# A change to a kernel

A Trainium2 kernel in raw Bass. Each change is traced through the code before it is run; then its result is given, and at the end why.

## The inputs

From the reference program:

~~~python
kernel_name = 'mk_metaformer_d2_conv_nchw128_r2_895375'
~~~

The reference program's inputs, by name, type and shape:

~~~text
x: float32 [8, 64, 112, 112]
L0_conv_wq: float32 [32, 64]
L0_conv_wk: float32 [32, 64]
L0_conv_wv: float32 [32, 64]
L0_conv_wo: float32 [64, 32]
L0_conv_bn_gamma: float32 [64]
L0_conv_bn_beta: float32 [64]
L0_conv_bn_mean: float32 [64]
L0_conv_bn_var: float32 [64]
L0_ffn_router_w: float32 [64, 8]
L0_ffn_router_b: float32 [8]
L0_ffn_expert_w: float32 [8, 64, 64]
L0_ffn_expert_b: float32 [8, 64]
L1_conv_pos: float32 [1, 64, 8, 8]
L1_conv_W_in: float32 [64, 256]
L1_conv_conv_w: float32 [128, 4]
L1_conv_conv_b: float32 [128]
L1_conv_W_xproj: float32 [128, 36]
L1_conv_W_dt: float32 [4, 128]
L1_conv_b_dt: float32 [128]
L1_conv_A_log: float32 [128, 16]
L1_conv_Dp: float32 [128]
L1_conv_W_out: float32 [128, 64]
L1_ffn_gate_w: float32 [32, 64]
L1_ffn_gate_b: float32 [32]
L1_ffn_weight1: float32 [32, 65, 256]
L1_ffn_weight2: float32 [32, 257, 64]
~~~

## The kernel

This version passes the check below. Parts that the changes do not touch are left out, as marked.

~~~python
from contextlib import ExitStack
import concourse.bass as bass
from concourse import mybir
F32 = mybir.dt.float32
BF16 = mybir.dt.bfloat16
U32 = mybir.dt.uint32
ALU = mybir.AluOpType
ACT = mybir.ActivationFunctionType
AX = mybir.AxisListType
P = 128
C = 64
WIN = 7
WT = WIN * WIN
WP = 64
NE = 8
WS = 8
ST = WS * WS
CONV = 4
NS = 16
RK = 4
DI = 128
EC = 32
HID = 256
TOPK = 8
BANK = 512
SLOTS = 2
RESET = 1.0e15
BIG = 1.0e30
UNIT = 16
TILES = 2 * UNIT
RA = 4
RH = 8
RC = 8
SMALL = 21
TAKEN = -3.0e38
def banks(n):
    return [(a, min(a + BANK, n)) for a in range(0, n, BANK)]
def program(nc, x, wq, wk, wv, wo, gamma, beta, mean, var, router_w, router_b, expert_w, expert_b,
            pos, w_in, conv_w, conv_b, w_xproj, w_dt, b_dt, a_log, d_skip, w_out,
            gate_w, gate_b, weight1, weight2, out, x2, x3, logits, tokens):
    B, _, H, W = x.shape
    HW = H * W
    NP = B // 2
    TA = WIN * W
    NWA = W // WIN
    SA = H // WIN
    TB = WS * W
    NWB = W // WS
    SB = H // WS
    NCH = TB // P
    def pairs(t):
        return t.rearrange("(k i) c h w -> k (i c) (h w)", i=2)
    x_v, out_v = pairs(x), pairs(out)
    with ExitStack() as top:
        def sbuf(name, shape, dt=F32, on=top):
            return on.enter_context(nc.sbuf_tensor(name, shape, dt))
        def psum(name, shape, dt=F32, on=top):
            return on.enter_context(nc.psum_tensor(name, shape, dt))
        phase_sems = []
        def new_sem(name, turn=0):
            handle = nc.alloc_semaphore(name=name)
            phase_sems.append(handle)
            if turn:
                nc.sync.sem_inc(handle, turn)
            return handle
        def end_phase():
            nc.clear_and_free_semaphores(phase_sems)
            phase_sems.clear()
            nc.all_engine_barrier()
        def new_sems(name, n=SLOTS, turn=0):
            return [new_sem(f"{name}{i}", turn) for i in range(n)]
        ident = sbuf("ident", [P, P])
        ident_bf = sbuf("ident_bf", [P, P], BF16)
        center = sbuf("center", [P, P])
        average = sbuf("average", [P, P])
        pos_t = sbuf("pos_t", [P, ST])
# ... lines 77 to 106 left out
        with ExitStack() as st:
# ... lines 108 to 118 left out
            taps = sbuf("taps", [P, DI, CONV], on=st)
            pq = psum("pq", [P, BANK], on=st)
            pv = psum("pv", [P, BANK], on=st)
            pd = psum("pd", [P, BANK], on=st)
            zeroed = new_sem("setup_zeroed")
            loaded = new_sem("setup_loaded")
# ... lines 125 to 158 left out
            with nc.Block() as block:
                @block.sync
                def _(sp):
                    sp.wait_ge(zeroed, 7)
                    for dst, src in loads:
                        with nc.allow_non_contiguous_dma(reason="small weights, once"):
                            sp.dma_start(dst, src).then_inc(loaded, 16)
                    sp.wait_ge(loaded, 16 * len(loads))
                @block.gpsimd
                def _(pool):
                    g = nc.gpsimd
                    n = [0]
                    def link(ins):
                        n[0] += 1
                        ins.then_inc(masks, 1)
                        pool.wait_ge(masks, n[0])
                    def mark(t, pattern, base=0):
                        link(g.affine_select(out=t, in_=t, compare_op=ALU.not_equal, fill=1.0, base=base,
                                             pattern=pattern, channel_multiplier=1))
# ... lines 178 to 188 left out
                    link(g.iota(rank8[:], pattern=[[-1, NE]], base=NE, channel_multiplier=0,
                                allow_small_or_imprecise_dtypes=True))
                @block.scalar
                def _(act):
                    act.wait_ge(zeroed, 10)
                    act.wait_ge(loaded, 16 * len(loads))
                    nc.scalar.activation(inv_row[:], bn_row[:, 3, :], ACT.Ln, bias=eps_bn[:]).then_inc(acts, 1)
                    act.wait_ge(acts, 1)
                    nc.scalar.activation(inv_row[:], inv_row[:], ACT.Exp, scale=-0.5).then_inc(acts, 1)
                    nc.scalar.activation(decay[:], decay[:], ACT.Exp).then_inc(acts, 1)
                @block.tensor
                def _(pe):
                    pe.wait_ge(loaded, 16 * len(loads))
                    nc.tensor.matmul(pq[:, 0:C], wq2[:].rearrange("m i c -> m (i c)"), wk_t[:],
                                     start=True, stop=True).then_inc(prods, 1)
                    nc.tensor.matmul(pv[:, 0:C], wv2[:].rearrange("m i c -> m (i c)"), wo_t[:],
                                     start=True, stop=True).then_inc(prods, 1)
                    nc.tensor.matmul(pd[:, 0:DI], wx4[:], wdt[:], start=True, stop=True).then_inc(prods, 1)
                @block.vector
                def _(dve):
# ... lines 209 to 219 left out
                    def link(ins):
                        n[0] += 1
                        ins.then_inc(dves, 1)
                        dve.wait_ge(dves, n[0])
                    link(v.tensor_tensor(center[:], ident[:], average[:], ALU.subtract))
                    link(v.tensor_tensor(inv_row[:], inv_row[:], bn_row[:, 0, :], ALU.mult))
                    link(v.tensor_tensor(tmp_row[:], inv_row[:], bn_row[:, 2, :], ALU.mult))
# ... lines 227 to 247 left out
        def phase_a():
            HALF = SA // SLOTS
            with ExitStack() as st:
                def sb(name, shape, dt=F32):
                    return [sbuf(f"{name}{i}", shape, dt, st) for i in range(SLOTS)]
                xt = sb("a_x", [P, TA])
                sq = sb("a_sq", [P, TA])
                xw = sb("a_xw", [P, NWA, WP])
                ts = sb("a_t", [P, NWA, WP])
# ... lines 257 to 260 left out
                sm = sb("a_sm", [P, NWA])
                x1 = sb("a_x1", [P, TA])
                xn = sb("a_xn", [P, TA])
                xd = [sbuf(f"a_xd{i}", [P, TA], F32, st) for i in range(2 * SLOTS)]
                xg = [sbuf(f"a_xg{i}", [P, TA], F32, st) for i in range(4 * SLOTS)]
                res = sb("a_res", [P, TA])
                lg = sb("a_lg", [W, 2 * WIN, NE])
                ex = sb("a_ex", [W, 2 * WIN, NE])
# ... lines 269 to 272 left out
                g3 = sb("a_g3", [W, WIN, 48], BF16)
                gt = sb("a_gt", [48, TA], BF16)
                pa = [psum(f"a_pa{i}", [P, 2 * BANK], F32, st) for i in range(SLOTS)]
                pb = [psum(f"a_pb{i}", [P, 2 * BANK], F32, st) for i in range(SLOTS)]
                def sems(name, turn=1):
                    return new_sems("a_" + name, SLOTS, turn)
# ... lines 279 to 294 left out
                def win(t):
                    return t[:].rearrange("p (r w c) -> p r w c", r=WIN, c=WIN)
                def by_win(t):
                    return t[:, :, 0:WT].rearrange("p w (r c) -> p r w c", r=WIN)
                T = NP * HALF
                def halves(eng, half):
                    half(0, 1, None, None)
                    with eng.Fori(1, T) as it:
                        half(1, it, 0, it)
                        half(0, it + 1, 1, it)
                    half(1, T, 0, T)
                    half(None, None, 1, T)
                with nc.Block() as block:
                    @block.sync
                    def _(sp):
                        def load(s, k, j, it):
                            sp.wait_ge(x1_ready[s], it)
                            sp.dma_start(xt[s][:], x_v[k, :, bass.ds((j * SLOTS + s) * TA, TA)]).then_inc(x_loaded[s], 16)
                        def store(s, it):
                            sp.wait_ge(res_ready[s], it + 1)
                            sp.dma_start(x2[:, bass.ds(((it - 1) * SLOTS + s) * TA, TA)], res[s][:]).then_inc(stored[s], 16)
                        def copies(s, it):
                            sp.wait_ge(xn_ready[s], it + 1)
                            for i in range(2):
                                src = xn[s][C * i:C * i + C, :]
                                for e in range(2):
                                    sp.dma_start(xd[2 * s + i][C * e:C * e + C, :], src).then_inc(copied[s], 16)
# ... lines 322 to 337 left out
                        copies(0, T)
                        store(1, T - 1)
                        copies(1, T)
                        store(0, T)
                        store(1, T)
                        for s in range(SLOTS):
                            sp.wait_ge(stored[s], 16 * (T + 1))
                    @block.gpsimd
                    def _(pool):
                        for s in range(SLOTS):
                            nc.gpsimd.memset(xw[s][:], 0.0).then_inc(pads_zero, 1)
                            nc.gpsimd.memset(pr[s][:], 0.0).then_inc(pads_zero, 1)
                    @block.scalar
                    def _(act):
                        a = nc.scalar.activation
                        def half(s, it, m, im):
                            if m is not None:
                                act.wait_ge(small[m], SMALL * im + 3)
                                a(ex[m][:], lg[m][:], ACT.Exp).then_inc(expl_ready[m], 1)
                            if s is not None:
                                act.wait_ge(xc_ready[s], it + 1)
                                a(sq[s][:], pa[s][:, 0:TA], ACT.Square).then_inc(sq_ready[s], 1)
                                act.wait_ge(var_ready[s], it + 1)
                                a(sq[s][:], pb[s][:, 0:TA], ACT.Ln, bias=eps_6[:]).then_inc(ln_ready[s], 1)
                                act.wait_ge(ln_ready[s], it + 1)
                                a(sq[s][:], sq[s][:], ACT.Exp, scale=-0.5).then_inc(rstd_ready[s], 1)
                                act.wait_ge(t_ready[s], it + 1)
                                a(ts[s][:].rearrange("p w t -> p (w t)"), pb[s][:, 0:NWA * WP], ACT.Copy).then_inc(ts_ready[s], 1)
                            if m is not None:
                                act.wait_ge(gtr_ready[m], im + 1)
                                a(gt[m][:].rearrange("g (r w) -> g r w", r=WIN),
                                  pb[m][0:48, 0:WIN * P].rearrange("g (r w) -> g r w", r=WIN)[:, :, 0:W], ACT.Copy).then_inc(gt_ready[m], 1)
                            if s is not None:
                                act.wait_ge(sub_ready[s], it + 1)
                                a(pr[s][:, :, 0:WT], pr[s][:, :, 0:WT], ACT.Exp).then_inc(exp_ready[s], 1)
                                act.wait_ge(tr_ready[s], it + 1)
                                a(pt[s][:].rearrange("p w t -> p (w t)"), pb[s][:, 0:NWA * WP], ACT.Copy).then_inc(pt_ready[s], 1)
                                act.wait_ge(xc2_ready[s], it + 1)
                                a(sq[s][:], pa[s][:, 0:TA], ACT.Square).then_inc(sq2_ready[s], 1)
                                act.wait_ge(var2_ready[s], it + 1)
                                a(sq[s][:], pb[s][:, 0:TA], ACT.Ln, bias=eps_bn[:]).then_inc(ln2_ready[s], 1)
                                act.wait_ge(ln2_ready[s], it + 1)
                                a(sq[s][:], sq[s][:], ACT.Exp, scale=-0.5).then_inc(rstd2_ready[s], 1)
                        nc.scalar.preload_act_table_set("natural_log_exp_and_others")
                        act.wait_ge(pads_zero, 2 * SLOTS)
                        halves(act, half)
                    @block.vector
                    def _(dve):
                        v = nc.vector
                        shape = [W, 2 * WIN, NE]
                        rank = rank8[0:W, :].unsqueeze(1).broadcast_to(shape)
                        bias = b_router[0:W, :].unsqueeze(1).broadcast_to(shape)
                        def half(s, it, m, im):
                            if s is not None:
                                score = pa[s][:].rearrange("p (w t) -> p w t", t=WP)[:, :, 0:WT]
                                row_max = mx[s][:].unsqueeze(2).broadcast_to([P, NWA, WT])
                            if m is not None:
                                wide = g1[m][:].unsqueeze(2).broadcast_to(shape)
                            def part(n):
                                return g3[m][:, :, 16 * n:16 * n + 16]
                            def rows(t):
                                return t[:].rearrange("p (r i) e -> p r (i e)", i=2)
                            def chain(n):
                                dve.wait_ge(small[m], SMALL * im + n)
                            def experts(lo, hi):
                                for x in range(lo, hi):
                                    if x == 0:
                                        dve.wait_ge(copied[m], 64 * im + 32)
                                    dve.wait_ge(gate_ready[m], NE * im + x + 1)
                                    if x >= 4:
                                        dve.wait_ge(moe_ready[m], NE // 2 * im + x // 2 - 1)
                                    v.tensor_tensor(xg[4 * m + x % 4][:], xd[2 * m + x % 2][:], pb[m][:, 0:TA], ALU.mult).then_inc(xg_ready[m], 1)
                            if m is not None:
                                dve.wait_ge(rout_ready[m], im + 1)
                                v.tensor_tensor(lg[m][:], pa[m][0:W, 0:2 * WIN * NE].rearrange("p (r e) -> p r e", e=NE), bias,
                                                ALU.add).then_inc(small[m], 1)
                                chain(1)
                                v.tensor_reduce(g1[m][:], lg[m][:], AX.X, ALU.max).then_inc(small[m], 1)
                                chain(2)
                                v.tensor_tensor(lg[m][:], lg[m][:], wide, ALU.subtract).then_inc(small[m], 1)
                                chain(3)
                                v.scalar_tensor_tensor(cd[m][:], lg[m][:], 0.0, rank, ALU.is_ge, ALU.mult).then_inc(small[m], 1)
                                chain(4)
                                v.tensor_reduce(g1[m][:], cd[m][:], AX.X, ALU.max).then_inc(small[m], 1)
                                chain(5)
                                v.tensor_tensor(o1[m][:], cd[m][:], wide, ALU.is_equal).then_inc(small[m], 1)
                                dve.wait_ge(expl_ready[m], im + 1)
                                chain(6)
                                v.scalar_tensor_tensor(lg[m][:], o1[m][:], -BIG, lg[m][:], ALU.mult, ALU.add).then_inc(small[m], 1)
                                chain(7)
                                v.tensor_reduce(g1[m][:], lg[m][:], AX.X, ALU.max).then_inc(small[m], 1)
                                chain(8)
                                v.tensor_tensor(cd[m][:], lg[m][:], wide, ALU.is_ge).then_inc(small[m], 1)
                                chain(9)
                                v.tensor_tensor(cd[m][:], cd[m][:], rank, ALU.mult).then_inc(small[m], 1)
                                chain(10)
                                v.tensor_reduce(g1[m][:], cd[m][:], AX.X, ALU.max).then_inc(small[m], 1)
                                chain(11)
                                v.tensor_tensor(o2[m][:], cd[m][:], wide, ALU.is_equal).then_inc(small[m], 1)
                                chain(12)
                                v.tensor_tensor(o1[m][:], o1[m][:], o2[m][:], ALU.add).then_inc(small[m], 1)
                                chain(13)
                                v.tensor_tensor(o1[m][:], o1[m][:], ex[m][:], ALU.mult).then_inc(small[m], 1)
                                chain(14)
                                v.tensor_reduce(g1[m][:], o1[m][:], AX.X, ALU.add).then_inc(small[m], 1)
                                chain(15)
                                v.reciprocal(g1[m][:], g1[m][:]).then_inc(small[m], 1)
                            if s is not None:
                                dve.wait_ge(rstd_ready[s], it + 1)
                                for side in range(2):
                                    ws = slice(side * (NWA // 2), (side + 1) * (NWA // 2))
                                    v.tensor_tensor(by_win(xw[s][:, side::2, :]), win(pa[s][:, 0:TA])[:, :, ws], win(sq[s])[:, :, ws],
                                                    ALU.mult).then_inc(xw_ready[s], 1)
                            if m is not None:
                                chain(16)
                                v.tensor_tensor(o1[m][:], o1[m][:], wide, ALU.mult).then_inc(small[m], 1)
                                chain(17)
                                v.tensor_copy(part(0), rows(o1[m])).then_inc(small[m], 1)
                                chain(18)
                                v.tensor_tensor(rows(cd[m]), rows(o1[m]), part(0), ALU.subtract).then_inc(small[m], 1)
                                chain(19)
                                v.tensor_copy(part(1), rows(cd[m])).then_inc(small[m], 1)
                                chain(20)
                                v.tensor_tensor(part(2), rows(cd[m]), part(1), ALU.subtract).then_inc(small[m], 1)
                                experts(0, 1)
                            if s is not None:
                                dve.wait_ge(score_ready[s], it + 1)
                                v.tensor_reduce(mx[s][:], score, AX.X, ALU.max).then_inc(max_ready[s], 1)
                            if m is not None:
                                experts(1, 2)
                            if s is not None:
                                dve.wait_ge(max_ready[s], it + 1)
                                v.tensor_tensor(pr[s][:, :, 0:WT], score, row_max, ALU.subtract).then_inc(sub_ready[s], 1)
                            if m is not None:
                                experts(2, 3)
                            if s is not None:
                                dve.wait_ge(exp_ready[s], it + 1)
                                v.tensor_reduce(sm[s][:], pr[s][:, :, 0:WT], AX.X, ALU.add).then_inc(sum_ready[s], 1)
                                dve.wait_ge(sum_ready[s], it + 1)
                                v.reciprocal(mx[s][:], sm[s][:]).then_inc(rec_ready[s], 1)
                                dve.wait_ge(rec_ready[s], it + 1)
                                v.tensor_tensor(pr[s][:, :, 0:WT], pr[s][:, :, 0:WT], row_max, ALU.mult).then_inc(prob_ready[s], 1)
                            if m is not None:
                                experts(3, 4)
                            if s is not None:
                                dve.wait_ge(v_ready[s], it + 1)
                                v.tensor_tensor(vw[s][:], pa[s][:, 0:NWA * WP].rearrange("p (w t) -> p w t", t=P),
                                                shift[:].unsqueeze(1).broadcast_to([P, NWA // 2, P]), ALU.add).then_inc(vw_ready[s], 1)
                            if m is not None:
                                experts(4, 6)
                            if s is not None:
                                dve.wait_ge(o_ready[s], it + 1)
                                v.tensor_tensor(win(x1[s]), by_win(pb[s][:].rearrange("p (w t) -> p w t", t=WP)), win(xt[s]),
                                                ALU.add).then_inc(x1_ready[s], 1)
                            if m is not None:
                                experts(6, 8)
                            if s is not None:
                                dve.wait_ge(rstd2_ready[s], it + 1)
                                v.tensor_tensor(xn[s][:], pa[s][:, 0:TA], sq[s][:], ALU.mult).then_inc(xn_ready[s], 1)
                            if m is not None:
                                dve.wait_ge(acc_ready[m], im + 1)
                                dve.wait_ge(stored[m], 16 * im)
                                v.tensor_tensor(res[m][:], pa[m][:, 0:TA], x1[m][:], ALU.add).then_inc(res_ready[m], 1)
                        dve.wait_ge(pads_zero, 2 * SLOTS)
                        halves(dve, half)
                    @block.tensor
                    def _(pe):
                        mm = nc.tensor.matmul
                        def strip(dst, weight, src):
                            for a, b in banks(TA):
                                last = mm(dst[:, a:b], weight, src[:, a:b], start=True, stop=True)
                            return last
                        def half(s, it, m, im):
                            def spread_gate(x):
                                for a, b in banks(TA):
                                    last = mm(pb[m][:, a:b], pick[:, NE // 2 * (x % 2) + x // 2, :], gt[m][:, a:b], start=True, stop=True)
                                last.then_inc(gate_ready[m], 1)
                            def experts(lo, hi):
                                for x in range(lo, hi):
                                    pe.wait_ge(xg_ready[m], NE * im + x + 1)
                                    if x < NE - 1:
                                        spread_gate(x + 1)
                                    if x % 2 == 0:
                                        continue
                                    for a, b in banks(TA):
                                        for i in range(2):
                                            last = mm(pa[m][C * i:C * i + C, a:b], w_exp[:, x // 2, :], xg[4 * m + (x - 1) % 4 + i][:, a:b],
                                                      start=(x == 1), stop=False)
                                    last.then_inc(moe_ready[m], 1)
                            if s is not None:
                                pe.wait_ge(x_loaded[s], 16 * it + 16)
                                pe.wait_ge(res_ready[s], it)
                                strip(pa[s], center[:], xt[s]).then_inc(xc_ready[s], 1)
                                pe.wait_ge(sq_ready[s], it + 1)
                                strip(pb[s], average[:], sq[s]).then_inc(var_ready[s], 1)
                                pe.wait_ge(xw_ready[s], 2 * it + 2)
                                for a, b in banks(NWA * WP):
                                    last = mm(pb[s][:, a:b], w_qk[:], xw[s][:].rearrange("p w t -> p (w t)")[:, a:b],
                                              start=True, stop=True)
                                last.then_inc(t_ready[s], 1)
                            if m is not None:
                                pe.wait_ge(small[m], SMALL * im + SMALL)
                                for r in range(WIN):
                                    last = mm(pb[m][0:48, r * P:r * P + W], g3[m][:, r, :], ident_bf[0:W, 0:W],
                                              start=True, stop=True)
                                last.then_inc(gtr_ready[m], 1)
                                pe.wait_ge(gt_ready[m], im + 1)
                                spread_gate(0)
                            if s is not None:
                                pe.wait_ge(pads_zero, 2 * SLOTS)
                                pe.wait_ge(ts_ready[s], it + 1)
                                for w in range(NWA):
                                    for i in range(2):
                                        r = slice(C * i, C * i + C)
                                        last = mm(pa[s][r, w * WP:w * WP + WT], ts[s][r, w, :], xw[s][r, w, 0:WT],
                                                  start=True, stop=True)
                                last.then_inc(score_ready[s], 1)
                            if m is not None:
                                experts(0, 2)
                            if s is not None:
                                pe.wait_ge(sub_ready[s], it + 1)
                                for w in range(NWA // 2):
                                    last = mm(pa[s][:, w * P:(w + 1) * P], xw[s][:, 2 * w:2 * w + 2, :].rearrange("p w t -> p (w t)"),
                                              w_vo[:], start=True, stop=True)
                                last.then_inc(v_ready[s], 1)
                            if m is not None:
                                experts(2, 3)
                            if s is not None:
                                pe.wait_ge(prob_ready[s], it + 1)
                                for w in range(NWA // 2):
                                    last = nc.tensor.transpose(pb[s][:, w * P:(w + 1) * P],
                                                               pr[s][:, 2 * w:2 * w + 2, :].rearrange("p w t -> p (w t)"), ident[:])
                                last.then_inc(tr_ready[s], 1)
                            if m is not None:
                                experts(3, 5)
                            if s is not None:
                                pe.wait_ge(pads_zero, 2 * SLOTS)
                                pe.wait_ge(pt_ready[s], it + 1)
                                pe.wait_ge(vw_ready[s], it + 1)
                                for w in range(NWA):
                                    side, q = w // (NWA // 2), w % (NWA // 2)
                                    h = slice(WP * side, WP * side + WP)
                                    for i in range(2):
                                        last = mm(pb[s][C * i:C * i + C, w * WP:w * WP + WT], vw[s][h, q, C * i:C * i + C],
                                                  pt[s][h, q, WP * i:WP * i + WT], start=True, stop=True)
                                last.then_inc(o_ready[s], 1)
                            if m is not None:
                                experts(5, 6)
                            if s is not None:
                                pe.wait_ge(x1_ready[s], it + 1)
                                strip(pa[s], center[:], x1[s]).then_inc(xc2_ready[s], 1)
                            if m is not None:
                                experts(6, 7)
                            if s is not None:
                                pe.wait_ge(sq2_ready[s], it + 1)
                                strip(pb[s], average[:], sq[s]).then_inc(var2_ready[s], 1)
                            if m is not None:
                                experts(7, 8)
                                for n in range(3):
                                    for a, b in banks(TA):
                                        last = mm(pa[m][:, a:b], b_exp3[:, n, :], gt[m][:, a:b], start=False, stop=(n == 2))
                                last.then_inc(acc_ready[m], 1)
                            if s is not None:
                                pe.wait_ge(xn_ready[s], it + 1)
                                for r in range(WIN):
                                    last = mm(pa[s][0:W, r * 2 * NE:(r + 1) * 2 * NE], xn[s][:, r * W:(r + 1) * W], w_router[:],
                                              start=True, stop=True)
                                last.then_inc(rout_ready[s], 1)
                        pe.wait_ge(pads_zero, 2 * SLOTS)
                        halves(pe, half)
        def phase_b():
            N = NP * SB
            HH = UNIT
            START = ("xc", "var", "conv", "z", "pre", "xp")
            EVEN = ("xc", "var", "conv", "pre", "xp", "z", "out")
            ODD = ("xc2", "var2", "conv", "pre", "xp", "z", "lgp", "tok")
            FINAL = ("out", "xc2", "var2", "lgp", "tok")
            NEXT = ("conv", "pre", "xp", "z")
            FIRST_TURN = [(0, n) for n in EVEN if n != "out"] + [(1, n) for n in NEXT]
            TURN = [(0, n) for n in EVEN] + [(1, n) for n in ODD]
            LAST_TURN = [(0, n) for n in NEXT + ("out",)] + [(1, n) for n in ("xc2", "var2", "lgp", "tok")]
            MIDDLE, FIRST, ALMOST, LAST = "middle", "first", "almost", "last"
            HALF = TB // 2
            SL = NWB * (CONV - 1 + ST)
            assert N >= 4
            def spot(i, name, it, kind):
                if kind == FIRST:
                    return len(START) + FIRST_TURN.index((i, name))
                if kind == LAST:
                    return len(START) + len(FIRST_TURN) + len(TURN) * (N - 2) + LAST_TURN.index((i, name))
                return len(TURN) * it + (len(START) + len(FIRST_TURN) - 2 * len(TURN) + TURN.index((i, name)))
            def spot_final(name):
                return len(START) + len(FIRST_TURN) + len(TURN) * (N - 2) + len(LAST_TURN) + FINAL.index(name)
            rows_d = nc.dram_tensor("d_rows", [2, 2 * NS, TB], F32, kind="Internal").ap()
            dt_d = nc.dram_tensor("d_dt", [2, P, TB], F32, kind="Internal").ap()
            dtu_d = nc.dram_tensor("d_dtu", [2, P, TB], F32, kind="Internal").ap()
            with ExitStack() as st:
                def sb(name, shape, dt=F32):
                    return sbuf("b_" + name, shape, dt, st)
                def ring(name, n):
                    return [sb(f"{name}{i}", [P, TB]) for i in range(n)]
                def sem(name, turn=1):
                    return new_sem("b_" + name, turn)
                def sems(name, n=2, turn=1):
                    return [sem(f"{name}{i}", turn) for i in range(n)]
                xt = sb("x", [P, TB])
                xr = sb("xr", [P, TB])
                sq = sb("sq", [P, TB])
                xc = sb("xc", [P, TB])
                seq = [sb(f"seq{i}", [P, NWB, CONV - 1 + ST]) for i in range(2)]
                x3s = sb("x3s", [P, TB])
                sq2 = sb("sq2", [P, TB])
                xl = sb("xl", [P, TB])
                lg = sb("lg", [2 * EC, TB])
                tok = sb("tok", [P, TB])
                gate = ring("gate", 2)
                yz = ring("yz", 2)
                u = ring("u", 2)
                dtb = sb("dt", [P, TB])
                soft = sb("soft", [P, TB])
                rows = [sb(f"rows{i}", [4 * NS, TB]) for i in range(2)]
                dts = ring("dts", 4)
                dus = ring("dus", 4)
                bt = ring("bt", 2)
                ct = ring("ct", 2)
                hh = ring("h", HH)
                aa = psum("b_a", [P, 2 * BANK], F32, st)
                bb = psum("b_b", [P, 2 * BANK], F32, st)
                ww = psum("b_w", [P, 2 * BANK], F32, st)
                yy = psum("b_y", [P, 2 * BANK], F32, st)
                pads_zero, aa_zero = sem("pads", 0), sem("aa0", 0)
                x_loaded, xr_loaded, shifted = (sem(n, v) for n, v in (("loaded", 0), ("xrl", 0), ("shifted", 0)))
                x3_stored, lg_stored, tok_stored = sem("x3st", 16), sem("lgst", 16), sem("tokst", 32)
                rows_stored, dt_stored, dtu_stored = ([sem(f"{n}{i}", 16 * i) for i in range(2)] for n in ("rowst", "dtst", "dtust"))
                dts_in, dus_in = (sems(n, 4, 16) for n in ("dtsin", "dusin"))
                bt_in, ct_in = (sems(n, 2, 48) for n in ("btin", "ctin"))
                made, moved = sem("made"), sem("moved")
                sq_ready, rstd_ready, xn_ready, seq_ready = (sem(n) for n in ("sq", "rstd", "xn", "seq"))
                abs_ready, e_ready, l_ready, dt_ready, dtu_ready = (sem(n) for n in ("abs", "e", "l", "dt", "dtu"))
                skip_ready, yz_ready, gate_ready = (sem(n) for n in ("skip", "yz", "gate"))
                a_done, h_done = (sem(n, 2 * TILES) for n in ("a", "h"))
                b_done, hc_done = sem("b", TILES - 8), sem("hc", TILES)
                pb_done, bt_spread, folded = (sem(n, 8) for n in ("pb", "spread", "fold"))
                sq2_ready, rstd2_ready, xl_ready = (sem(n) for n in ("sq2", "rstd2", "xl"))
                nc.all_engine_barrier()
                def win(t):
                    return t[:, 0:TB].rearrange("p (r w c) -> p r w c", r=WS, c=WS)
                def seqs(t):
                    return t[:, 0:TB].rearrange("p (w r c) -> p r w c", r=WS, c=WS)
                def half(t, k):
                    return t[:, HALF * k:HALF * k + HALF]
                def bank(t, k):
                    return t[:, BANK * k:BANK * k + HALF]
                def steps(t):
                    return t.rearrange("p (w t) -> p w t", t=ST)[:, :, 1:ST]
                tokens_v = tokens.rearrange("(i r p) c -> i p r c", i=2, p=P)
                def unit_no(i, it):
                    return it * 2 + i
                def tile_no(i, t, it):
                    return it * TILES + (UNIT * i + t + 1)
                def row_no(i, row, it):
                    return it * 8 + (4 * i + row + 1)
                def half_no(i, t, k, it):
                    return it * (2 * TILES) + (2 * UNIT * i + 2 * t + k + 1)
                def b_no(i, t, it):
                    return it * (TILES - 8) + ((UNIT - 4) * i + t - t // 4)
                def turns(unit):
                    def run(eng):
                        for i in range(2):
                            unit(i, 1, FIRST)
                        with eng.Fori(2, N - 1) as it:
                            for i in range(2):
                                unit(i, it, MIDDLE)
                        for it, kind in ((N - 1, ALMOST), (N, LAST)):
                            for i in range(2):
                                unit(i, it, kind)
                    return run
                with nc.Block() as block:
                    @block.sync
                    def _(sp):
                        def load_dts(b, par):
                            src = dt_d[par, 32 * b:32 * b + 32, :].unsqueeze(1).broadcast_to([32, 4, TB])
                            sp.dma_start(dts[b][:], src).then_inc(dts_in[b], 16)
                        def load_dus(b, par):
                            src = dtu_d[par, 32 * b:32 * b + 32, :].unsqueeze(1).broadcast_to([32, 4, TB])
                            sp.dma_start(dus[b][:], src).then_inc(dus_in[b], 16)
                        def load_bt(m, par):
                            src = rows_d[par, 4 * m:4 * m + 4, :].unsqueeze(0).broadcast_to([32, 4, TB])
                            sp.dma_start(bt[m % 2][:], src).then_inc(bt_in[m % 2], 16)
                        def load_ct(m, par):
                            src = rows_d[par, NS + 4 * m:NS + 4 * m + 4, :].unsqueeze(0).broadcast_to([32, 4, TB])
                            sp.dma_start(ct[m % 2][:], src).then_inc(ct_in[m % 2], 16)
                        def shift_seq(o):
                            sp.wait_ge(seq_ready, 2 * o + 1)
                            for i in range(2):
                                flat = seq[i][:].rearrange("p w t -> p (w t)")
                                sp.dma_start(flat[C * (1 - i):C * (1 - i) + C, 0:SL - 2],
                                             flat[C * i:C * i + C, 2:SL]).then_inc(shifted, 16)
                        def store_rows(par):
                            sp.dma_start(rows_d[par, :, :], rows[par][0:2 * NS, :]).then_inc(rows_stored[par], 16)
                        def store_dt(par, o):
                            sp.wait_ge(dt_ready, o)
                            sp.dma_start(dt_d[par, :, :], dtb[:]).then_inc(dt_stored[par], 16)
                        def store_dtu(par, o):
                            sp.wait_ge(dtu_ready, o)
                            sp.dma_start(dtu_d[par, :, :], soft[:]).then_inc(dtu_stored[par], 16)
                        def store_tokens(p):
                            for i in range(2):
                                sp.dma_start(tokens_v[i, :, bass.ds(p * NCH, NCH), :],
                                             tok[:].rearrange("p (n i c) -> p n i c", i=2, c=C)[:, :, i, :]).then_inc(tok_stored, 16)
                        def unit(i, it, kind):
# ... lines 749 to 753 left out
                            if i == 1 and kind in (FIRST, MIDDLE):
                                sp.dma_start(xt[:], x2[:, bass.ds((it + 1) * TB, TB)]).then_inc(x_loaded, 16)
                            if i == 0 and kind != FIRST:
                                sp.dma_start(xr[:], x2[:, bass.ds((it - 2) * TB, TB)]).then_inc(xr_loaded, 16)
# ... lines 758 to 795 left out
                            if i == 1 and kind != FIRST:
# ... lines 797 to 799 left out
                                store_tokens(it - 2)
                        sp.dma_start(xt[:], x2[:, 0:TB]).then_inc(x_loaded, 16)
                        sp.wait_ge(made, START.index("xc") + 2)
                        sp.dma_start(xt[:], x2[:, TB:2 * TB]).then_inc(x_loaded, 16)
                        shift_seq(1)
                        store_dt(0, 2)
# ... lines 806 to 830 left out
                        def products(j, o):
                            pool.wait_ge(l_ready, o)
                            nc.gpsimd.tensor_tensor(dtb[:], dtb[:], soft[:], ALU.add).then_inc(dt_ready, 1)
                            pool.wait_ge(dt_ready, o)
                            nc.gpsimd.tensor_tensor(soft[:], dtb[:], u[j][:], ALU.mult).then_inc(dtu_ready, 1)
                        def norm(c, o):
                            pool.wait_ge(rstd_ready, o + 1)
                            pool.wait_ge(moved, c + 2)
                            nc.gpsimd.tensor_tensor(xc[:], xc[:], sq[:], ALU.mult).then_inc(xn_ready, 1)
                        def final_norm(c, q):
                            pool.wait_ge(rstd2_ready, q + 1)
                            pool.wait_ge(moved, c + 2)
                            nc.gpsimd.tensor_tensor(xl[:], xl[:], sq2[:], ALU.mult).then_inc(xl_ready, 1)
# ... lines 844 to 856 left out
                        def inputs(i, m, it):
                            if m == 0:
                                pool.wait_ge(dus_in[0], 16 * unit_no(i, it))
                            pool.wait_ge(bt_in[m % 2], it * 64 + (32 * i + 16 * (m // 2)))
                            pool.wait_ge(folded, row_no(i, m, it) - 4)
                            nc.gpsimd.tensor_tensor(hh[4 * m][:], dus[0][:], bt[m % 2][:], ALU.mult).then_inc(pb_done, 1)
# ... lines 863 to 894 left out
                        def move(c, dst, func=ACT.Copy, rows=P, **more):
                            act.wait_ge(made, c + 2)
                            a(dst, ww[0:rows, 0:TB], func, **more).then_inc(moved, 1)
                        def softplus_start(c):
                            act.wait_ge(made, c + 2)
                            a(soft[:], ww[:, 0:TB], ACT.Abs, bias=dt_bias[:]).then_inc(abs_ready, 1)
                            a(dtb[:], ww[:, 0:TB], ACT.Relu, bias=dt_bias[:]).then_inc(moved, 1)
                        def softplus_end(o):
                            act.wait_ge(abs_ready, o)
                            a(soft[:], soft[:], ACT.Exp, scale=-1.0).then_inc(e_ready, 1)
                            act.wait_ge(e_ready, o)
                            a(soft[:], soft[:], ACT.Ln, bias=one_col[:]).then_inc(l_ready, 1)
                        def norm_start(c, o):
                            act.wait_ge(seq_ready, 2 * o - 1)
                            act.wait_ge(made, c + 2)
                            a(sq[:], ww[:, 0:TB], ACT.Square).then_inc(sq_ready, 1)
                            a(xc[:], ww[:, 0:TB], ACT.Copy).then_inc(moved, 1)
                        def norm_end(c):
                            act.wait_ge(made, c + 2)
                            a(sq[:], ww[:, 0:TB], ACT.Ln, bias=eps_6[:]).then_inc(moved, 1)
                            act.wait_ge(moved, c + 2)
                            a(sq[:], sq[:], ACT.Exp, scale=-0.5).then_inc(rstd_ready, 1)
                        def final_start(c, o):
                            act.wait_ge(xl_ready, o)
                            act.wait_ge(made, c + 2)
                            a(sq2[:], ww[:, 0:TB], ACT.Square).then_inc(sq2_ready, 1)
                            a(xl[:], ww[:, 0:TB], ACT.Copy).then_inc(moved, 1)
                        def final_end(c):
                            act.wait_ge(made, c + 2)
                            a(sq2[:], ww[:, 0:TB], ACT.Ln, bias=eps_bn[:]).then_inc(moved, 1)
                            act.wait_ge(moved, c + 2)
                            a(sq2[:], sq2[:], ACT.Exp, scale=-0.5).then_inc(rstd2_ready, 1)
# ... lines 927 to 997 left out
                        def inputs(t, i, it):
                            if t < 4:
                                dve.wait_ge(dus_in[t], 16 * unit_no(i, it))
                            if t % 4 == 1:
                                dve.wait_ge(bt_spread, row_no(i, t // 4, it))
                                dve.wait_ge(folded, row_no(i, t // 4, it) - 4)
                            v.tensor_tensor(hh[t][:], dus[t % 4][:], bb[:, 0:TB], ALU.mult).then_inc(b_done, 1)
                        def scan(t, i, it):
                            if t % 4:
                                dve.wait_ge(b_done, b_no(i, t, it))
                            else:
                                dve.wait_ge(pb_done, row_no(i, t // 4, it))
                            for k in range(2):
                                dve.wait_ge(a_done, half_no(i, t, k, it))
                                v.tensor_tensor_scan(half(hh[t], k), bank(aa, k), half(hh[t], k), 0.0,
                                                     ALU.mult, ALU.add).then_inc(h_done, 1)
                        def scan_before(t, i, it):
                            if t:
                                scan(t - 1, i, it)
                            elif i:
                                scan(UNIT - 1, 0, it)
                            else:
                                scan(UNIT - 1, 1, it - 1)
                        def gated(j, row, o):
                            dve.wait_ge(folded, row)
                            dve.wait_ge(gate_ready, o)
                            v.tensor_tensor(yz[j][:], yy[:, 0:TB], gate[j][:], ALU.mult).then_inc(yz_ready, 1)
                        def residual(c, q):
                            dve.wait_ge(made, c + 2)
                            dve.wait_ge(x3_stored, 16 * q)
                            dve.wait_ge(xr_loaded, 16 * q)
                            v.tensor_tensor(win(x3s), seqs(ww), win(xr), ALU.add).then_inc(moved, 1)
# ... lines 1030 to 1045 left out
                    def _(pe):
                        mm = nc.tensor.matmul
                        def strip(c, weight, src, rows=slice(0, P)):
                            pe.wait_ge(moved, c + 1)
                            for lo, hi in banks(TB):
                                last = mm(ww[rows, lo:hi], weight, src[:, lo:hi], start=True, stop=True)
                            last.then_inc(made, 1)
                        def windows(c, src, weights, shifts):
                            pe.wait_ge(moved, c + 1)
                            for lo, hi in banks(TB):
                                for n, (weight, shift) in enumerate(zip(weights, shifts)):
                                    last = mm(ww[:, lo:hi], weight, src[:, lo // ST:hi // ST, shift:shift + ST],
                                              start=(n == 0), stop=(n == len(weights) - 1))
                            last.then_inc(made, 1)
                        def conv(c, i, o):
                            pe.wait_ge(shifted, 32 * o)
                            windows(c, seq[i], [w_conv[:, i, k, :] for k in range(CONV // 2)], range(CONV // 2))
                        def gate_in(c, i):
                            windows(c, seq[i], [w_z[:, i, :]], [CONV - 1])
                        def norm_start(c, o):
                            pe.wait_ge(x_loaded, 16 * o)
                            strip(c, center[:], xt)
                        def norm_end(c, o):
                            pe.wait_ge(sq_ready, o + 1)
                            strip(c, average[:], sq)
                        def skip_start(i, o):
                            pe.wait_ge(yz_ready, o - 1)
                            for lo, hi in banks(TB):
                                last = mm(yy[:, lo:hi], skip[:], u[i][:, lo:hi], start=True, stop=False)
                            last.then_inc(skip_ready, 1)
                        def spread_row(row, i, it):
                            pe.wait_ge(b_done, b_no(i, 4 * row - 1, it) if row else b_no(i, UNIT - 1, it) - (UNIT - 4))
                            for k, (lo, hi) in enumerate(banks(TB)):
                                q = slice(2 * NS * k, 2 * NS * k + NS)
                                last = mm(bb[:, lo:hi], spread_b[q, row, :], rows[i][q, lo:hi], start=True, stop=True)
                            last.then_inc(bt_spread, 1)
                        def fold_row(row, done):
                            pe.wait_ge(hc_done, done)
                            for lo, hi in banks(TB):
                                for b in range(4):
                                    last = mm(yy[32 * b:32 * b + 32, lo:hi], fold[:], hh[4 * row + b][:, lo:hi],
                                              start=False, stop=(row == 3))
                            last.then_inc(folded, 1)
                        def out_proj(c, o):
                            pe.wait_ge(yz_ready, o)
                            pe.wait_ge(moved, c + 1)
                            for lo, hi in banks(TB):
                                for i in range(2):
                                    last = mm(ww[C * i:C * i + C, lo:hi], w_out_t[:], yz[i][:, lo:hi], start=True, stop=True)
                            last.then_inc(made, 1)
                        def final_start(c):
                            strip(c, center[:], x3s)
                        def final_end(c, q):
                            pe.wait_ge(sq2_ready, q + 1)
                            strip(c, average[:], sq2)
                        def final_products(c, q):
                            pe.wait_ge(xl_ready, q + 1)
                            strip(c, w_gate[:], xl, rows=slice(0, 2 * EC))
                        def transposes(c):
                            pe.wait_ge(moved, c + 1)
                            for n in range(NCH):
                                last = nc.tensor.transpose(ww[:, n * P:(n + 1) * P], xl[:, n * P:(n + 1) * P], ident[:])
                            last.then_inc(made, 1)
# ... lines 1109 to 1161 left out
        def phase_c():
            IMG = min(4, B)
            R = IMG * EC
            CK = TB if HW // TB % 2 == 0 else TB // 2
            NK = HW // CK
            with ExitStack() as st:
                def sb(name, shape, dt=F32):
                    return sbuf("c_" + name, shape, dt, st)
                def sem(name, turn=0):
                    return new_sem("c_" + name, turn)
# ... lines 1172 to 1192 left out
                ys = [sb(f"y{i}", [P, CK]) for i in range(2)]
                pt = psum("c_pt", [P, BANK], F32, st)
                ph = psum("c_ph", [P, BANK], F32, st)
                po = psum("c_po", [P, BANK], F32, st)
                pr = psum("c_pr", [P, BANK], F32, st)
                py = [psum(f"c_py{i}", [P, 2 * BANK], F32, st) for i in range(2)]
                w_loaded, l_loaded, zeroed, top_ready, neg_ready, exp_ready, e8_ready = (
                    sem(n) for n in ("wl", "ll", "zero", "top", "neg", "exp", "e8"))
# ... lines 1201 to 1206 left out
                DV = 6 + TOPK
                for tile in range(B // IMG):
# ... lines 1209 to 1214 left out
                    with nc.Block() as block:
# ... lines 1216 to 1243 left out
                        def _(pool):
                            pool.wait_ge(idx_ready, tile + 1)
                            for n in range(TOPK):
                                nc.gpsimd.indirect_dma_start(out=rows[:, n, :], out_offset=None, in_=tokens,
                                                             in_offset=bass.IndirectOffsetOnAxis(ap=idx[:, n:n + 1], axis=0)).then_inc(gathered, 16)
                        @block.scalar
                        def _(act):
                            a = nc.scalar.activation
                            act.wait_ge(neg_ready, tile + 1)
                            a(gt[:], lt[:], ACT.Exp, bias=neg[:], accum_out=tot[:]).then_inc(exp_ready, 1)
                            a(p8[:], top[:], ACT.Exp, bias=neg[:]).then_inc(e8_ready, 1)
                            act.wait_ge(h_ready, tile + 1)
                            a(hid[:].rearrange("p e b -> p (e b)"), ph[:, 0:2 * EC * IMG], ACT.Gelu).then_inc(gelu_ready, 1)
# ... lines 1257 to 1271 left out
                            def link(ins):
                                n[0] += 1
                                ins.then_inc(chain, 1)
                                dve.wait_ge(chain, n[0])
# ... lines 1276 to 1307 left out
                        def _(pe):
                            mm = nc.tensor.matmul
                            pe.wait_ge(chain, DV * (tile + 1))
                            nc.tensor.transpose(pt[0:C, 0:R], pool_t[:], ident[0:R, 0:R]).then_inc(tr_ready, 1)
# ... lines 1312 to 1314 left out
                            for x in range(EC):
                                for h in range(2):
                                    at = (2 * x + h) * IMG
                                    last = mm(ph[:, at:at + IMG], w1[:, x, h * P:(h + 1) * P], by_expert[:, x, :], start=True, stop=True)
                            last.then_inc(h_ready, 1)
                            pe.wait_ge(gelu_ready, tile + 1)
                            for x in range(EC):
                                dst = po[0:C, x * IMG:(x + 1) * IMG]
                                for h in range(2):
                                    mm(dst, w2[:, x, h, :], hid[:, 2 * x + h, :], start=(h == 0), stop=False)
                                last = mm(dst, w2b[:, x, :], ones[:], start=False, stop=True)
                            last.then_inc(o_ready, 1)
                            pe.wait_ge(ot_ready, tile + 1)
# ... lines 1328 to 1330 left out
                            for kk, turn in turns:
                                with pe.Fori(0, turn) as j:
                                    done = j + (tile * per + kk * half + 1)
                                    for s in range(2):
                                        pe.wait_ge(y_ready[s], done)
                                        for a, b in banks(CK):
                                            last = mm(py[s][:, a:b], mix[:, kk, :], gt[:, bass.ds((j * 2 + s) * CK + a, b - a)],
                                                      start=True, stop=True)
                                        last.then_inc(y_prod[s], 1)
        end_phase()
# ... lines 1341 to 1346 left out
_INS = ['x', 'L0_conv_wq', 'L0_conv_wk', 'L0_conv_wv', 'L0_conv_wo', 'L0_conv_bn_gamma', 'L0_conv_bn_beta',
# ... lines 1348 to 1351 left out
def kernel(**inputs):
# ... lines 1353 to 1357 left out
    args = [nc.dram_tensor(f"in_{name}", arrays[f"in_{name}"].shape, F32, kind="ExternalInput").ap() for name in _INS]
    b, c, h, w = arrays["in_x"].shape
    out = nc.dram_tensor("out", [b, c, h, w], F32, kind="ExternalOutput").ap()
    x2 = nc.dram_tensor("x2", [2 * c, b // 2 * h * w], F32, kind="Internal").ap()
    x3 = nc.dram_tensor("x3", [2 * c, b // 2 * h * w], F32, kind="Internal").ap()
    logits = nc.dram_tensor("logits", [2 * EC, b // 2 * h * w], F32, kind="Internal").ap()
    tokens = nc.dram_tensor("tokens", [b * h * w, C], F32, kind="Internal").ap()
# ... lines 1365 to 1368 left out
~~~

## The check

Each version is built for the chip and then run in the instruction-level simulator with its race detector on. The run must end, and the outputs must be finite and agree with the reference within bounds. A version can fail by a data race, a semaphore race, a deadlock, NaN or inf, wrong values, a read of memory that it has not written, or a refusal by the build. The simulator fills memory that was never written with NaN and refuses most reads of bytes that still belong to an earlier tile.

## Change 1, to the kernel above

~~~diff
--- before.py
+++ after.py
@@ -530,6 +530,9 @@
                                 strip(pa[s], center[:], xt[s]).then_inc(xc_ready[s], 1)
                                 pe.wait_ge(sq_ready[s], it + 1)
                                 strip(pb[s], average[:], sq[s]).then_inc(var_ready[s], 1)
+                                if m is not None:
+                                    for n in range(3):
+                                        mm(pb[m][:, 0:BANK], center[:], xt[s][:, 0:BANK], start=True, stop=True)
                                 pe.wait_ge(xw_ready[s], 2 * it + 2)
                                 for a, b in banks(NWA * WP):
                                     last = mm(pb[s][:, a:b], w_qk[:], xw[s][:].rearrange("p w t -> p (w t)")[:, a:b],
~~~

### Trace

1. The diff has one hunk, in phase A's TensorE `half`. After `strip(pb[s], average[:], sq[s]).then_inc(var_ready[s], 1)`, when both `s` and `m` are set, three matmuls write `pb[m][:, 0:BANK]` (first bank of the other slot's tile, 128 partitions, 512 fp32) from `center` and `xt[s][:, 0:BANK]`. They have no waits and no increments.

2. Calls that run them: `half(1, it, 0, it)` writes `pb[0]`, `half(0, it + 1, 1, it)` writes `pb[1]`, and `half(1, T, 0, T)` writes `pb[0]`. `half(0, 1, None, None)` and `half(None, None, 1, T)` skip them. In the first two forms slot m ran its s-part in the call just before, with turn number equal to `im`.

3. Legality. The output is one bank of fp32 in PSUM and both operands are fp32 SBUF. With W = 128 (from the kernel name), TA = 896, so `0:512` lies inside `xt[s]`. This is the same shape as the first piece of `strip(pa[s], center[:], xt[s])`. No space is added.

4. Earlier accessors of `pb[m]`. The last ones, from the previous half where m was s:
- DVE reads `pb[s]` for `x1` and increments `x1_ready`; PE waited `x1_ready[s] >= it + 1`.
- PE writes var2 with `strip(pb[s], average[:], sq[s])`.
- ACT reads `a(sq[s][:], pb[s][:, 0:TA], ACT.Ln, bias=eps_bn[:])`.
Can the new write overtake the Ln read? The chain is `ln2_ready`, then Exp and `rstd2_ready`, then DVE's `xn` and `xn_ready`, then `pe.wait_ge(xn_ready[s], it + 1)` at the end of that PE half. That wait precedes the new matmuls in PE's stream, so the read is complete. Older `experts` reads of `pb[m]` were covered by the `xg_ready` waits.

5. Later accessors of `pb[m]`. The next is PE's `mm(pb[m][0:48, r * P:r * P + W], g3..., start=True)`. The Trainium skill, "TensorE: Matmul & The Clock Gate", states that matmuls start and end in program order. The new matmuls contract over all 128 rows, so they are not a separate row tile. ACT's read of `pb[m][0:48, ...]` waits for `gtr_ready[m]`, incremented by the last of those later matmuls. With W = P, r = 0..6 overwrite columns 0..895, so nothing stale is read. `spread_gate` rewrites `0:TA` with `start=True` before each DVE read gated by `gate_ready`. No accumulation group is open in `pb[m]`; the expert sums live in `pa[m]`. Values are unaffected.

6. The read of `xt[s]`: is it written first? `pe.wait_ge(x_loaded[s], 16 * it + 16)` stands earlier in the same half, so the load is done.

7. Can the next load overwrite `xt[s]` during the new reads? `load` waits `sp.wait_ge(x1_ready[s], it)`. The calls to `load` are in lines left out, so the argument is not seen, but the count can be worked out. `sems` defaults to turn 1, and the definitions are left out. With that default the load for turn `it` passes at `x1_ready >= it`, reached after turn `it - 1`'s x1 op. This agrees with `pe.wait_ge(x1_ready[s], it + 1)` for the turn's own x1. DVE's x1 op also reads `xt[s]` and is the last reader in a turn. It waits for `o_ready[s] >= it + 1`, incremented by a PE matmul later in program order than the new ones. The new matmuls carry no increment, yet `t_ready`, `score_ready` and `o_ready` all come from later matmuls that finish after them, by the order in step 5. The reload of `xt[s]` therefore follows the reads.

8. Trips by hand.
- it = 1, `half(1, 1, 0, 1)`: writes `pb[0]` after `xn_ready[0] >= 2` from `half(0, 1)` and reads `xt[1]` after `x_loaded[1] >= 32`.
- `half(0, 2, 1, 1)`: writes `pb[1]` after `xn_ready[1] >= 2` and reads `xt[0]` after `x_loaded[0] >= 48`.
- Middle, it = 5: `pb[0]` after `xn_ready[0] >= 6`; `pb[1]` after `xn_ready[1] >= 6`.
- Last, `half(1, T, 0, T)`: `pb[0]` after `xn_ready[0] >= T + 1`, waited in `half(0, T, 1, T - 1)`.
Every trip has its covering wait.

9. Bank collisions. The Trainium skill, "PSUM — Partial Sum Buffer", warns that two engines on one bank and quadrant collide even at different addresses. While the new matmuls run, ACT's m-work before `gtr_ready` touches only `ex` and `lg` in SBUF, and its s-work reads `pa[s]` and `pb[s]`. DVE reads `pa[m]` for the router and `pa[s]` for `xw`. Each tile is 2 × 512 fp32, two whole banks; four tiles fill the eight banks, so `pb[m]`'s first bank is PE's alone until `gtr_ready[m]`.

10. Semaphores. No increment or wait is added or moved, so counts are unchanged and no cycle can form. The matmuls sit between the `var_ready` increment and the `xw_ready` wait and only delay PE.

11. Weighing. No fault was found. The riskiest new access is the write to `pb[m]`'s first bank against ACT's var2 `Ln` read from the previous half. `pe.wait_ge(xn_ready[s], it + 1)` closes it through the `ln2_ready` and `rstd2_ready` chain. The written data is overwritten before any read, so the matmuls are filler that keeps PE busy. The forecast is a pass.

Verdict before the run: it passes the check (chance of passing: 88 in 100).

### Result

The version passed the check. It also gave the right result on a Trainium2 chip.

## Why change 1 passed

A near version failed with a data race:

~~~text
PsumBankConflict: PSUM bank conflict (core 0): Activation READ(a_pb0) and the earlier PE WRITE(a_pb0) both use PSUM bank 5, partitions 0-31, and nothing orders them: the earlier instruction is PE instruction #13 and engine Activation is only synchronized with PE instructions through #7.
Prior Instruction I-1211 :  PE Matmult out=[dt.float32@a_pb0_set+784:[[1024, 128], [1, 240]]] in=[dt.float32@a_x0_set:[[784, 128], [1, 240]], dt.float32@center_set:[[128, 128], [1, 128]]] start_tensor_calc=True stop_tensor_calc=True tile_size=(128, 128) tile_position=(0, 0) 
[cut]
~~~

From that version to this one:

~~~diff
--- before.py
+++ after.py
@@ -531,6 +531,7 @@
                                 pe.wait_ge(sq_ready[s], it + 1)
                                 strip(pb[s], average[:], sq[s]).then_inc(var_ready[s], 1)
-                                for n in range(6):
-                                    mm(pb[s][:, TA:2 * BANK], center[:], xt[s][:, 0:2 * BANK - TA], start=True, stop=True)
+                                if m is not None:
+                                    for n in range(3):
+                                        mm(pb[m][:, 0:BANK], center[:], xt[s][:, 0:BANK], start=True, stop=True)
                                 pe.wait_ge(xw_ready[s], 2 * it + 2)
                                 for a, b in banks(NWA * WP):
~~~

The rule comes from the Trainium skill, "PSUM — Partial Sum Buffer": two engines on one bank and quadrant collide even at different columns. The message agrees.

The near version wrote `pb[s][:, TA:2 * BANK]`. The message's offset 784 and count 240 give TA = 784 and columns 784..1023, in the second bank of `a_pb0` (bank 5). The read is `a(sq[s][:], pb[s][:, 0:TA], ACT.Ln, bias=eps_6[:])`, which covers columns 512..783 of that bank and waits only on `var_ready[s]`. The six fillers follow that increment: 13 − 7 = 6, matching #7 and #13. ScalarE's later reads of that tile wait on `t_ready[s]` or on later increments, which all follow the fillers, so only this read fits the message.

This version writes `pb[m][:, 0:BANK]`. The last access to that tile by another engine is ScalarE's `Ln` with `eps_bn` in the previous half. It is ordered by `ln2_ready`, `rstd2_ready`, VectorE's `xn` product and `pe.wait_ge(xn_ready[s], it + 1)`, which precedes the fillers in TensorE's stream.

The next such access waits `gtr_ready[m]`, incremented by a later matmul. Matmuls end in program order, as step 5 cites. That read takes only `[:, :, 0:W]` of each block of 128 columns, which the `g3` matmuls overwrite with `start=True`. `if m is not None` skips the first half, which has no slot `m`.

The trace in hindsight. Steps 4, 5 and 9 decided it: the `xn_ready` chain before the write, `gtr_ready[m]` after it.

Step 3 is false in "W = 128 (from the kernel name), TA = 896". The message shows rows of 784, so TA = 784 and W = 112; `0:512` still fits.

Step 5 is false in "With W = P, r = 0..6 overwrite columns 0..895". They write 128r..128r+111, ending at 879. The 16-column gaps in the first bank keep filler, unread because ScalarE slices `[:, :, 0:W]`.

Step 7 rested on left-out `load` calls and semaphore start values; the run raised no race on `xt`.

To carry over. When filler matmuls are added into PSUM, check that no other engine can access the target bank between the last TensorE wait before them and the next increment after them; unused columns of a bank being read are not free.
